# A four-convolution GNN kernel in raw Bass: node passes, edge gather and segmented scan, and the semaphore counts between five engines

A Trainium2 kernel in raw Bass, reviewed for correctness before it was run.

## The reference

~~~python
import numpy as np
import jax
import jax.numpy as jnp
def _softmax(x, axis=-1):
    return jax.nn.softmax(x, axis=axis)
def _gelu(x):
    return jax.nn.gelu(x, approximate=True)
def _silu(x):
    return jax.nn.silu(x)
def _sigmoid(x):
    return jax.nn.sigmoid(x)
def _layernorm(x, axis=-1, eps=1e-05):
    m = jnp.mean(x, axis=axis, keepdims=True)
    v = jnp.var(x, axis=axis, keepdims=True)
    return (x - m) / jnp.sqrt(v + eps)
def _scatter_add(tgt, idx, src, axis=0):
    return tgt.at[idx].add(src)
def _segment_sum(src, seg, n):
    return jax.ops.segment_sum(src, seg, n)
kernel_name = 'mk_gnn_preln_d2_gnn_r8_78eeea'
def setup_inputs(seed: int=0):
    np.random.seed(seed)
    _w = jnp.asarray
    def _rec_inputs():
        import jax
        import jax.numpy as jnp
        _gk = jax.random.key(seed)
        x = -0.0001006 + 1 * jax.random.normal(jax.random.fold_in(_gk, 1), (6250, 96), jnp.float32)
        _s = jax.random.randint(jax.random.fold_in(_gk, 2), (100000,), 0, 6250, jnp.int32)
        _d = jax.random.randint(jax.random.fold_in(_gk, 3), (100000,), 0, 6250, jnp.int32)
        _loop = jnp.arange(6250, dtype=jnp.int32)
        src = jnp.concatenate([_s, _d, _loop])
        dst = jnp.concatenate([_d, _s, _loop])
        _o = jnp.argsort(dst, stable=True)
        src = src[_o]
        dst = dst[_o]
        edge_attr_32 = 0.000196303 + 1.00016 * jax.random.normal(jax.random.fold_in(_gk, 12), (206250, 32), jnp.float32)
        return (x, src, dst, edge_attr_32)
    x, src, dst, edge_attr_32 = _rec_inputs()
    def _L0_gnn_setup():
        import jax, jax.numpy as jnp
        import numpy as np
        N, E = (6250, 100000)
        DIN = DOUT = 96
        DE = 32
        def _egnn_conv(x, src, dst, edge_attr, W_msg, W_edge, W_root, b):
            msg = x[src] @ W_msg + edge_attr @ W_edge
            agg = jax.ops.segment_max(msg, dst, num_segments=x.shape[0])
            agg = jnp.where(jnp.isneginf(agg), 0.0, agg)
            return agg + x @ W_root + b
        key = jax.random.key(seed)
        ks = jax.random.split(key, 10)
        rn = lambda k, sh, sc: jax.random.normal(k, sh, jnp.float32) * sc
        return {'X': rn(ks[0], (N, DIN), 1.0), 'edge_index': jax.random.randint(ks[1], (2, E), 0, N, jnp.int32), 'edge_attr': rn(ks[2], (E, DE), 1.0), 'W1_msg': rn(ks[3], (DIN, DOUT), DIN ** (-0.5)), 'W1_edge': rn(ks[4], (DE, DOUT), DE ** (-0.5)), 'W1_root': rn(ks[5], (DIN, DOUT), DIN ** (-0.5)), 'b1': jnp.zeros((DOUT,), jnp.float32), 'W2_msg': rn(ks[6], (DOUT, DOUT), DOUT ** (-0.5)), 'W2_edge': rn(ks[7], (DE, DOUT), DE ** (-0.5)), 'W2_root': rn(ks[8], (DOUT, DOUT), DOUT ** (-0.5)), 'b2': jnp.zeros((DOUT,), jnp.float32)}
    _L0_gnn_all = _L0_gnn_setup()
    _L0_gnn_in = {k: v for k, v in _L0_gnn_all.items() if k in ('W1_msg', 'W1_edge', 'W1_root', 'b1', 'W2_msg', 'W2_edge', 'W2_root', 'b2')}
    del _L0_gnn_all
    def _L1_gnn_setup():
        import jax, jax.numpy as jnp
        import numpy as np
        N_NODES = 6250
        N_EDGES = 100000
        D_IN = 96
        D_HID = 96
        D_OUT = 96
        def _mean_agg(x, src, dst, n_nodes):
            msg = x[src]
            summed = jax.ops.segment_sum(msg, dst, num_segments=n_nodes)
            deg = jax.ops.segment_sum(jnp.ones((src.shape[0],), x.dtype), dst, num_segments=n_nodes)
            return summed / jnp.maximum(deg, 1.0)[:, None]
        def _sage_conv(x, src, dst, W_self, W_neigh, b):
            agg = _mean_agg(x, src, dst, x.shape[0])
            return x @ W_self + agg @ W_neigh + b
        key = jax.random.key(seed)
        ks = jax.random.split(key, 9)
        s = 0.05
        return {'x': jax.random.normal(ks[0], (N_NODES, D_IN), jnp.float32), 'src': jax.random.randint(ks[1], (N_EDGES,), 0, N_NODES), 'dst': jax.random.randint(ks[2], (N_EDGES,), 0, N_NODES), 'W_self1': jax.random.normal(ks[3], (D_IN, D_HID), jnp.float32) * s, 'W_neigh1': jax.random.normal(ks[4], (D_IN, D_HID), jnp.float32) * s, 'b1': jnp.zeros((D_HID,), jnp.float32), 'W_self2': jax.random.normal(ks[5], (D_HID, D_OUT), jnp.float32) * s, 'W_neigh2': jax.random.normal(ks[6], (D_HID, D_OUT), jnp.float32) * s, 'b2': jnp.zeros((D_OUT,), jnp.float32)}
    _L1_gnn_all = _L1_gnn_setup()
    _L1_gnn_in = {k: v for k, v in _L1_gnn_all.items() if k in ('W_self1', 'W_neigh1', 'b1', 'W_self2', 'W_neigh2', 'b2')}
    del _L1_gnn_all
    return {'x': x, 'src': src, 'dst': dst, 'edge_attr_32': edge_attr_32, 'L0_gnn_W1_msg': _L0_gnn_in['W1_msg'], 'L0_gnn_W1_edge': _L0_gnn_in['W1_edge'], 'L0_gnn_W1_root': _L0_gnn_in['W1_root'], 'L0_gnn_b1': _L0_gnn_in['b1'], 'L0_gnn_W2_msg': _L0_gnn_in['W2_msg'], 'L0_gnn_W2_edge': _L0_gnn_in['W2_edge'], 'L0_gnn_W2_root': _L0_gnn_in['W2_root'], 'L0_gnn_b2': _L0_gnn_in['b2'], 'L1_gnn_W_self1': _L1_gnn_in['W_self1'], 'L1_gnn_W_neigh1': _L1_gnn_in['W_neigh1'], 'L1_gnn_b1': _L1_gnn_in['b1'], 'L1_gnn_W_self2': _L1_gnn_in['W_self2'], 'L1_gnn_W_neigh2': _L1_gnn_in['W_neigh2'], 'L1_gnn_b2': _L1_gnn_in['b2']}
def reference(x, src, dst, edge_attr_32, L0_gnn_W1_msg, L0_gnn_W1_edge, L0_gnn_W1_root, L0_gnn_b1, L0_gnn_W2_msg, L0_gnn_W2_edge, L0_gnn_W2_root, L0_gnn_b2, L1_gnn_W_self1, L1_gnn_W_neigh1, L1_gnn_b1, L1_gnn_W_self2, L1_gnn_W_neigh2, L1_gnn_b2):
    import jax
    import jax.numpy as jnp
    def _L0_gnn_ref(X, edge_index, edge_attr, W1_msg, W1_edge, W1_root, b1, W2_msg, W2_edge, W2_root, b2):
        import jax, jax.numpy as jnp
        import numpy as np
        N, E = (6250, 100000)
        DIN = DOUT = 96
        DE = 32
        def _egnn_conv(x, src, dst, edge_attr, W_msg, W_edge, W_root, b):
            msg = x[src] @ W_msg + edge_attr @ W_edge
            agg = jax.ops.segment_max(msg, dst, num_segments=x.shape[0])
            agg = jnp.where(jnp.isneginf(agg), 0.0, agg)
            return agg + x @ W_root + b
        src, dst = (edge_index[0], edge_index[1])
        c1 = jax.nn.leaky_relu(_egnn_conv(X, src, dst, edge_attr, W1_msg, W1_edge, W1_root, b1))
        c2 = jax.nn.leaky_relu(_egnn_conv(c1, src, dst, edge_attr, W2_msg, W2_edge, W2_root, b2))
        return c2
    def _L1_gnn_ref(x, src, dst, W_self1, W_neigh1, b1, W_self2, W_neigh2, b2):
        import jax, jax.numpy as jnp
        import numpy as np
        N_NODES = 6250
        N_EDGES = 100000
        D_IN = 96
        D_HID = 96
        D_OUT = 96
        def _mean_agg(x, src, dst, n_nodes):
            msg = x[src]
            summed = jax.ops.segment_sum(msg, dst, num_segments=n_nodes)
            deg = jax.ops.segment_sum(jnp.ones((src.shape[0],), x.dtype), dst, num_segments=n_nodes)
            return summed / jnp.maximum(deg, 1.0)[:, None]
        def _sage_conv(x, src, dst, W_self, W_neigh, b):
            agg = _mean_agg(x, src, dst, x.shape[0])
            return x @ W_self + agg @ W_neigh + b
        h = _sage_conv(x, src, dst, W_self1, W_neigh1, b1)
        h = jax.nn.relu(h)
        h = _sage_conv(h, src, dst, W_self2, W_neigh2, b2)
        return h
    edge_index = jnp.stack([src, dst])
    h = jnp.maximum(_layernorm(x, axis=-1), 0.0)
    x = x + _L0_gnn_ref(h, edge_index, edge_attr_32, L0_gnn_W1_msg, L0_gnn_W1_edge, L0_gnn_W1_root, L0_gnn_b1, L0_gnn_W2_msg, L0_gnn_W2_edge, L0_gnn_W2_root, L0_gnn_b2)
    h = jnp.maximum(_layernorm(x, axis=-1), 0.0)
    x = x + _L1_gnn_ref(h, src, dst, L1_gnn_W_self1, L1_gnn_W_neigh1, L1_gnn_b1, L1_gnn_W_self2, L1_gnn_W_neigh2, L1_gnn_b2)
    return x
_drawn_inputs = setup_inputs
def setup_inputs(seed=0):
    import zlib
    import numpy as np
    out = dict(_drawn_inputs(seed))
    spreads = {'L0_gnn_b1': (0.0, 0.305),
     'L0_gnn_b2': (0.0, 0.444),
     'L1_gnn_b1': (0.0, 0.8),
     'L1_gnn_b2': (0.0, 0.308)}
    factors = {}
    for name, (base, spread) in spreads.items():
        noise = np.random.default_rng([zlib.crc32(name.encode()), seed]).standard_normal(out[name].shape)
        drawn = base * np.exp(spread * noise) if base else spread * noise
        out[name] = jnp.asarray(drawn.astype(out[name].dtype))
    for name, factor in factors.items():
        out[name] = (out[name] * factor).astype(out[name].dtype)
    return out
~~~

## The kernel

A first version; none has passed the check yet.

The kernel runs two max-aggregating edge convolutions and two mean-aggregating SAGE convolutions over edges sorted by destination. Node passes 0 and 2 normalise features, and each node pass before a convolution multiplies its features by the message and root weights together. Message rows are then gathered per edge through a DRAM table and reduced with a segmented scan on the Vector engine. The scanned rows go back to DRAM, and the last row of each segment is gathered as the aggregate. All engines run unrolled-by-slot loops, and counting semaphores started with credits let slots be reused.

~~~python
import concourse.bass as bass
from concourse import mybir
from contextlib import ExitStack
N = 6250
D = 96
DA = 32
E = 206250
P = 128
CHUNK = P
CPG = 4
GROUP = CPG * CHUNK
GPI = 4
TURN = GPI * GROUP
TURNS = -(-E // TURN)
EP = TURNS * TURN
CHUNKS = EP // CHUNK
GROUPS = EP // GROUP
B = 10
H = B // 2
NT = -(-N // (B * P)) * B
NTURNS = NT // B
FULL = N // P
REST = N - FULL * P
ZROW = EP
BIG = 3.3895313892515355e38
EPS = 1e-5
CONVS = 4
MAXC = (0, 1)
def gnn_kernel(nc: bass.Bass, x, src_t, dst_t, dst_line, attr_t,
               w_msg1, w_edge1, w_root1, b1, w_msg2, w_edge2, w_root2, b2,
               s_self1, s_neigh1, sb1, s_self2, s_neigh2, sb2, out):
    fp32 = mybir.dt.float32
    bf16 = mybir.dt.bfloat16
    i32 = mybir.dt.int32
    u32 = mybir.dt.uint32
    ALU = mybir.AluOpType
    ACT = mybir.ActivationFunctionType
    ds = bass.ds
    table = nc.dram_tensor("table", (NT * P, D), fp32, kind="Internal").ap()
    scanned_rows = nc.dram_tensor("scanned_rows", (EP + 1, D), fp32, kind="Internal").ap()
    masks = nc.dram_tensor("masks", (2, EP), bf16, kind="Internal").ap()
    ctx = ExitStack()
    with ctx:
        def sb(name, shape, dt=fp32):
            return ctx.enter_context(nc.sbuf_tensor(name, shape, dt))
        def pb(name, shape, dt=fp32):
            return ctx.enter_context(nc.psum_tensor(name, shape, dt))
        def sem(name):
            return ctx.enter_context(nc.semaphore(name))
        ident = sb("ident", [P, P])
        tri = sb("tri", [P, P])
        ones = sb("ones", [P, P])
        iota_i = sb("iota_i", [P, P], i32)
        iota_b = sb("iota_b", [P, P], bf16)
        zbf = sb("zbf", [P, P], bf16)
        zrow = sb("zrow", [1, D])
        w_cat = [sb(f"w_cat{c}", [D, 2 * D]) for c in range(CONVS)]
        w_edge = [sb(f"w_edge{c}", [P, GPI, D]) for c in MAXC]
        bias = [sb(f"bias{c}", [P, D]) for c in range(CONVS)]
        src_i = sb("src_i", [P, CHUNKS], i32)
        dst_i = sb("dst_i", [P, CHUNKS], i32)
        line = sb("line", [P, CHUNKS], i32)
        prev = sb("prev", [P, CHUNKS], i32)
        hi_b = sb("hi_b", [P, CHUNKS], bf16)
        lo_b = sb("lo_b", [P, CHUNKS], bf16)
        mask_max = sb("mask_max", [P, CHUNKS], bf16)
        mask_sum = sb("mask_sum", [P, CHUNKS], bf16)
        hot_lo = sb("hot_lo", [P, GPI * CPG, P], bf16)
        hot_hi = sb("hot_hi", [P, GPI * CPG, NT], bf16)
        idx = sb("idx", [P, GPI, CPG], i32)
        rows = sb("rows", [P, GPI, CPG, D])
        attr = sb("attr", [P, GROUP])
        mask = sb("mask", [D, GPI, GROUP], bf16)
        scan = sb("scan", [D, GPI, GROUP])
        back = sb("back", [P, GPI, CPG * D])
        xs = sb("xs", [P, NT, D])
        root = sb("root", [P, NT, D])
        y = sb("y", [P, NT, D])
        deg = sb("deg", [P, NT])
        nonzero = sb("nonzero", [P, NT])
        inv_deg = sb("inv_deg", [P, NT])
        tot = sb("tot", [P, NT])
        pre = sb("pre", [P, NT])
        endf = sb("endf", [P, NT])
        end_i = sb("end_i", [P, NT], i32)
        part = sb("part", [P, NT], i32)
        part2 = sb("part2", [P, NT], i32)
        end_row = sb("end_row", [P, NT], i32)
        end_idx = sb("end_idx", [P, B], i32)
        agg = sb("agg", [P, B, D])
        feat = sb("feat", [P, B, D])
        tmp = sb("tmp", [P, D])
        stats = sb("stats", [P, 6])
        mv = sb("mv", [P, 2])
        std = sb("std", [P, 1])
        rstd = sb("rstd", [P, 1])
        featT = sb("featT", [D, 2, P])
        msg = sb("msg", [P, B, D])
        epsc = sb("epsc", [P, 1])
        ps_msg = [pb(f"ps_msg{g}", [P, GROUP]) for g in range(GPI)]
        ps_back = [pb(f"ps_back{g}", [P, GROUP]) for g in range(2)]
        ps_deg = pb("ps_deg", [P, GROUP])
        ps_cum = pb("ps_cum", [P, GROUP])
        weights_in = sem("weights_in")
        edges_in = sem("edges_in")
        nodes_in = sem("nodes_in")
        zeroed = sem("zeroed")
        masks_made = sem("masks_made")
        masks_stored = sem("masks_stored")
        pool_const = sem("pool_const")
        dve_step = sem("dve_step")
        hot_made = sem("hot_made")
        hot_used = sem("hot_used")
        deg_made = sem("deg_made")
        deg_copied = sem("deg_copied")
        cum_made = sem("cum_made")
        end_rows_made = sem("end_rows_made")
        idx_staged = sem("idx_staged")
        gathered = [sem(f"gathered{g}") for g in range(GPI)]
        attr_in = sem("attr_in")
        mask_in = [sem(f"mask_in{g}") for g in range(GPI)]
        msgs_made = sem("msgs_made")
        scan_done = sem("scan_done")
        back_made = sem("back_made")
        back_copied = sem("back_copied")
        back_stored = [sem(f"back_stored{g}") for g in range(GPI)]
        end_staged = sem("end_staged")
        agg_in = [sem(f"agg_in{h}") for h in range(2)]
        feat_made = sem("feat_made")
        feat_turned = sem("feat_turned")
        featT_copied = sem("featT_copied")
        prod_made = sem("prod_made")
        msg_copied = sem("msg_copied")
        root_made = sem("root_made")
        table_stored = [sem(f"table_stored{h}") for h in range(2)]
        std_made = sem("std_made")
        var_made = sem("var_made")
        out_made = sem("out_made")
        out_stored = sem("out_stored")
        block = ctx.enter_context(nc.Block())
        W_DMAS = 2 * CONVS + GPI * len(MAXC) + CONVS
        @block.sync
        def _(sp):
            sp.wait_ge(zeroed, 1)
            sp.dma_start(xs[:, 0:FULL, :], x[0:FULL * P, :].rearrange("(t p) d -> p t d", p=P)).then_inc(nodes_in, 16)
            sp.dma_start(xs[0:REST, FULL, :], x[FULL * P:N, :]).then_inc(nodes_in, 16)
            sp.dma_start(line[:, :], dst_line[1:1 + EP].rearrange("(p c) -> p c", p=P)).then_inc(edges_in, 16)
            sp.dma_start(prev[:, :], dst_line[0:EP].rearrange("(p c) -> p c", p=P)).then_inc(edges_in, 16)
            sp.dma_start(src_i[:, :], src_t).then_inc(edges_in, 16)
            sp.dma_start(dst_i[:, :], dst_t).then_inc(edges_in, 16)
            for c, (wm, wr, b) in enumerate([(w_msg1, w_root1, b1), (w_msg2, w_root2, b2),
                                             (s_neigh1, s_self1, sb1), (s_neigh2, s_self2, sb2)]):
                sp.dma_start(w_cat[c][:, 0:D], wm).then_inc(weights_in, 16)
                sp.dma_start(w_cat[c][:, D:2 * D], wr).then_inc(weights_in, 16)
                sp.dma_start(bias[c][:, :], b.rearrange("(a d) -> a d", a=1).to_broadcast([P, D])).then_inc(weights_in, 16)
            for c, we in enumerate([w_edge1, w_edge2]):
                for g in range(GPI):
                    sp.dma_start(w_edge[c][DA * g:DA * g + DA, g, :], we).then_inc(weights_in, 16)
            sp.dma_start(scanned_rows[ZROW:ZROW + 1, :], zrow[0:1, :]).then_inc(masks_stored, 16)
            sp.wait_ge(masks_made, 1)
            sp.dma_start(masks[0, :].rearrange("(p c) -> p c", p=P), mask_max[:, :]).then_inc(masks_stored, 16)
            sp.dma_start(masks[1, :].rearrange("(p c) -> p c", p=P), mask_sum[:, :]).then_inc(masks_stored, 16)
            sp.wait_ge(masks_stored, 48)
            for c in range(CONVS):
                with sp.Fori(0, NTURNS) as i:
                    for h in range(2):
                        sp.wait_ge(msg_copied, (i + c * NTURNS) * B + (h + 1) * H)
                        sp.dma_start(
                            table[ds(i * (B * P) + h * H * P, H * P), :].rearrange("(t p) d -> p t d", p=P),
                            msg[:, h * H:(h + 1) * H, :]).then_inc(table_stored[h], 16)
                with sp.Fori(0, TURNS) as i:
                    for g in range(GPI):
                        if g == 0 and c in MAXC:
                            sp.wait_ge(msgs_made, i * GPI + c * GROUPS + GPI)
                            sp.dma_start(attr[:, :], attr_t[ds(i * P, P), :]).then_inc(attr_in, 16)
                        sp.wait_ge(scan_done, i * GPI + c * GROUPS + g + 1)
                        m = masks[0 if c in MAXC else 1, ds(i * TURN + g * GROUP, GROUP)]
                        sp.dma_start(mask[:, g, :], m.rearrange("(a e) -> a e", a=1).to_broadcast([D, GROUP])).then_inc(mask_in[g], 16)
            sp.wait_ge(out_made, 1)
            sp.dma_start(out[0:FULL * P, :].rearrange("(t p) d -> p t d", p=P), y[:, 0:FULL, :]).then_inc(out_stored, 16)
            sp.dma_start(out[FULL * P:N, :], y[0:REST, FULL, :]).then_inc(out_stored, 16)
            sp.wait_ge(out_stored, 32)
        @block.gpsimd
        def _(pool):
            pool.memset(xs[:, FULL:NT, :], 0.0)
            pool.memset(zrow[:, :], 0.0)
            pool.memset(w_edge[0][:, :, :], 0.0)
            pool.memset(w_edge[1][:, :, :], 0.0)
            pool.memset(scan[:, :, :], 0.0).then_inc(zeroed, 1)
            pool.memset(zbf[:, :], 0.0)
            pool.memset(epsc[:, :], EPS)
            pool.memset(ones[:, :], 1.0)
            pool.memset(ident[:, :], 0.0).then_inc(pool_const, 1)
            pool.wait_ge(pool_const, 1)
            pool.affine_select(out=ident[:, :], in_=ident[:, :], compare_op=ALU.not_equal, fill=1.0,
                               base=0, pattern=[[-1, P]], channel_multiplier=1)
            pool.affine_select(out=tri[:, :], in_=ones[:, :], compare_op=ALU.is_ge, fill=0.0,
                               base=0, pattern=[[1, P]], channel_multiplier=-1)
            pool.iota(iota_i[:, :], pattern=[[1, P]], base=0, channel_multiplier=0).then_inc(pool_const, 1)
            for c in range(CONVS):
                pool.wait_ge(table_stored[0], 16 * NTURNS * (c + 1))
                pool.wait_ge(table_stored[1], 16 * NTURNS * (c + 1))
                with pool.Fori(0, TURNS) as i:
                    for g in range(GPI):
                        n = i * GPI + c * GROUPS + g
                        pool.wait_ge(idx_staged, n + 1)
                        pool.wait_ge(msgs_made, n + 1)
                        pool.wait_ge(table_stored[0], 16 * NTURNS * (c + 1))
                        for k in range(CPG):
                            pool.indirect_dma_start(
                                rows[:, g, k, :], None, table,
                                bass.IndirectOffsetOnAxis(ap=idx[:, g, k:k + 1], axis=0)).then_inc(gathered[g], 16)
                for g in range(GPI):
                    pool.wait_ge(back_stored[g], 16 * TURNS * (c + 1))
                if c == 0:
                    pool.wait_ge(end_rows_made, 1)
                with pool.Fori(0, NTURNS) as i:
                    for h in range(2):
                        for s in range(h * H, (h + 1) * H):
                            n = (i + c * NTURNS) * B + s
                            pool.wait_ge(feat_made, n + 1)
                            pool.tensor_copy(end_idx[:, s:s + 1], end_row[:, ds(i * B + s, 1)]).then_inc(end_staged, 1)
                            pool.wait_ge(end_staged, n + 1)
                            pool.wait_ge(end_rows_made, 1)
                            pool.indirect_dma_start(
                                agg[:, s, :], None, scanned_rows,
                                bass.IndirectOffsetOnAxis(ap=end_idx[:, s:s + 1], axis=0)).then_inc(agg_in[h], 16)
        @block.scalar
        def _(act):
            for c in range(CONVS + 1):
                with act.Fori(0, NTURNS) as i:
                    for s in range(B):
                        n = (i + c * NTURNS) * B + s
                        if c in (0, 2):
                            k = (i + (c // 2) * NTURNS) * B + s
                            act.wait_ge(var_made, k + 1)
                            nc.scalar.activation(std[:, :], mv[:, 1:2], ACT.Sqrt, bias=epsc[:, 0:1]).then_inc(std_made, 1)
                        if c < CONVS:
                            act.wait_ge(feat_turned, n + 1)
                            act.wait_ge(prod_made, n + 1)
                            nc.scalar.copy(featT[:, s % 2, :], ps_msg[s % 2][0:D, 0:P]).then_inc(featT_copied, 1)
                            act.wait_ge(prod_made, n + 3)
                            if s in (0, H):
                                act.wait_ge(table_stored[s // H], (i + c * NTURNS) * 16)
                            nc.scalar.copy(msg[:, s, :], ps_msg[2 + s % 2][:, 0:D]).then_inc(msg_copied, 1)
                if c == CONVS:
                    break
                with act.Fori(0, TURNS) as i:
                    def stage(g):
                        act.wait_ge(gathered[g], (i + c * TURNS) * (16 * CPG))
                        nc.scalar.copy(idx[:, g, :], src_i[:, ds((i * GPI + g) * CPG, CPG)]).then_inc(idx_staged, 1)
                    for g in range(GPI):
                        stage(g)
                    for g in range(GPI):
                        n = i * GPI + c * GROUPS + g
                        act.wait_ge(back_made, n + GPI + 1)
                        act.wait_ge(back_stored[g], (i + c * TURNS) * 16)
                        nc.scalar.copy(back[:, g, :], ps_back[g % 2][:, 0:CPG * D]).then_inc(back_copied, 1)
                        act.wait_ge(back_copied, n + 3)
                        act.dma_start(
                            scanned_rows[ds((i * GPI + g) * GROUP, GROUP), :].rearrange("(p k) d -> p (k d)", k=CPG),
                            back[:, g, :]).then_inc(back_stored[g], 16)
        @block.tensor
        def _(pe):
            pe.sem_inc(msgs_made, GPI)
            pe.sem_inc(back_made, GPI)
            pe.sem_inc(prod_made, 2)
            pe.wait_ge(weights_in, 16 * W_DMAS)
            pe.wait_ge(pool_const, 2)
            for c in range(CONVS):
                with pe.Fori(0, NTURNS) as i:
                    for s in range(B):
                        n = (i + c * NTURNS) * B + s
                        pe.wait_ge(feat_made, n + B + 1)
                        pe.wait_ge(featT_copied, n + 1)
                        nc.tensor.transpose(ps_msg[s % 2][0:D, 0:P], feat[:, s, :], ident[:, :]).then_inc(feat_turned, 1)
                        pe.wait_ge(featT_copied, n + 3)
                        pe.wait_ge(msg_copied, n)
                        pe.wait_ge(root_made, n + 1)
                        nc.tensor.matmul(ps_msg[2 + s % 2][:, 0:2 * D], featT[:, s % 2, :], w_cat[c][:, :],
                                         start=True, stop=True).then_inc(prod_made, 1)
                if c == 0:
                    nc.tensor.matmul(ps_deg[:, 0:NT], zbf[:, :], zbf[:, 0:NT], start=True, stop=False)
                with pe.Fori(0, TURNS) as i:
                    def gather_in(g):
                        n = i * GPI + c * GROUPS + g
                        pe.wait_ge(scan_done, n + 1)
                        if c in MAXC:
                            if g == 0:
                                pe.wait_ge(attr_in, (i + c * TURNS + 1) * 16)
                            nc.tensor.matmul(ps_msg[g][0:D, :], w_edge[c][:, g, :], attr[:, :], start=True, stop=False)
                        pe.wait_ge(gathered[g], (i + c * TURNS + 1) * (16 * CPG))
                        for k in range(CPG):
                            o = ps_msg[g][0:D, k * CHUNK:(k + 1) * CHUNK]
                            if c in MAXC:
                                last = nc.tensor.matmul(o, rows[:, g, k, :], ident[:, :], start=False, stop=k == CPG - 1)
                            else:
                                last = nc.tensor.transpose(o, rows[:, g, k, :], ident[:, :])
                        last.then_inc(msgs_made, 1)
                    def scan_out(g):
                        n = i * GPI + c * GROUPS + g
                        pe.wait_ge(scan_done, n + GPI + 1)
                        pe.wait_ge(back_copied, n + 1)
                        for k in range(CPG):
                            last = nc.tensor.transpose(ps_back[g % 2][:, k * D:(k + 1) * D],
                                                       scan[:, g, k * CHUNK:(k + 1) * CHUNK], ident[0:D, 0:D])
                        last.then_inc(back_made, 1)
                    if c == 0:
                        pe.wait_ge(hot_made, i + 1)
                        for k in range(GPI * CPG):
                            last = nc.tensor.matmul(ps_deg[:, 0:NT], hot_lo[:, k, :], hot_hi[:, k, :], start=False,
                                                    stop=False)
                        last.then_inc(hot_used, 1)
                    for g in range(GPI):
                        gather_in(g)
                        if g >= 1:
                            scan_out(g - 1)
                    scan_out(GPI - 1)
                if c == 0:
                    nc.tensor.matmul(ps_deg[:, 0:NT], zbf[:, :], zbf[:, 0:NT], start=False, stop=True).then_inc(deg_made, 1)
                    pe.wait_ge(deg_copied, 1)
                    nc.tensor.matmul(ps_cum[:, 0:NT], tri[:, :], deg[:, :], start=True, stop=True)
                    nc.tensor.matmul(ps_cum[:, NT:2 * NT], ones[:, :], deg[:, :], start=True, stop=True).then_inc(cum_made, 1)
        @block.vector
        def _(dve):
            steps = [0, 0]
            def link(ins):
                ins.then_inc(dve_step, 1)
                steps[0] += 1
                dve.wait_ge(dve_step, steps[0])
            dve.sem_inc(scan_done, GPI)
            dve.sem_inc(feat_made, B)
            dve.sem_inc(featT_copied, 2)
            dve.sem_inc(msg_copied, 0) if False else None
            dve.wait_ge(edges_in, 64)
            link(nc.vector.tensor_tensor(line[:, :].bitcast(fp32), line[:, :], prev[:, :], ALU.not_equal))
            nc.vector.tensor_scalar(mask_max[:, :], line[:, :].bitcast(fp32), -BIG, None, ALU.mult)
            nc.vector.tensor_scalar(mask_sum[:, :], line[:, :].bitcast(fp32), -1.0, 1.0, ALU.mult, ALU.add).then_inc(masks_made, 1)
            link(nc.vector.tensor_scalar(prev[:, :], dst_i[:, :], 7, None, ALU.logical_shift_right))
            nc.vector.tensor_copy(hi_b[:, :], prev[:, :])
            link(nc.vector.tensor_scalar(line[:, :], dst_i[:, :], P - 1, None, ALU.bitwise_and))
            link(nc.vector.tensor_copy(lo_b[:, :], line[:, :]))
            dve.wait_ge(pool_const, 2)
            link(nc.vector.tensor_copy(iota_b[:, :], iota_i[:, :]))
            dve.wait_ge(nodes_in, 32)
            dve.wait_ge(weights_in, 16 * W_DMAS)
            def node_pass(c):
                links = [0]
                per = {0: 5, 1: 2, 2: 8, 3: 3, 4: 3}[c]
                base = steps[0]
                with dve.Fori(0, NTURNS) as i:
                    def hop(ins, s):
                        ins.then_inc(dve_step, 1)
                        links[0] += 1
                        dve.wait_ge(dve_step, i * (per * B) + base + links[0])
                    for s in range(B):
                        n = (i + c * NTURNS) * B + s
                        t = ds(i * B + s, 1)
                        f = feat[:, s, :]
                        if c < CONVS:
                            dve.wait_ge(feat_turned, n) if False else None
                        if c > 0:
                            h = s // H
                            dve.wait_ge(agg_in[h], (i + (c - 1) * NTURNS) * (16 * H) + 16 * H)
                            r = root[:, t, :].rearrange("p t d -> p (t d)")
                            if c in (1, 2):
                                hop(nc.vector.tensor_tensor(tmp[:, :], agg[:, s, :], r, ALU.add), s)
                            else:
                                hop(nc.vector.tensor_scalar(agg[:, s, :], agg[:, s, :], inv_deg[:, t], None, ALU.mult), s)
                                hop(nc.vector.tensor_tensor(tmp[:, :], agg[:, s, :], r, ALU.add), s)
                        xt = xs[:, t, :].rearrange("p t d -> p (t d)")
                        if c == 1:
                            hop(nc.vector.scalar_tensor_tensor(f, tmp[:, :], 0.01, tmp[:, :], ALU.mult, ALU.max), s)
                        if c == 2:
                            hop(nc.vector.scalar_tensor_tensor(tmp[:, :], tmp[:, :], 0.01, tmp[:, :], ALU.mult, ALU.max), s)
                            hop(nc.vector.tensor_tensor(xt, xt, tmp[:, :], ALU.add), s)
                        if c in (0, 2):
                            k = (i + (c // 2) * NTURNS) * B + s
                            dve.wait_ge(nodes_in, 32)
                            hop(nc.vector.bn_stats(stats[:, :], xt), s)
                            dve.wait_ge(nodes_in, 32)
                            hop(nc.vector.bn_aggr(mv[:, :], stats[:, :]), s)
                            dve.sem_inc(var_made, 1)
                            dve.wait_ge(std_made, k + 1)
                            hop(nc.vector.reciprocal(rstd[:, :], std[:, :]), s)
                            hop(nc.vector.tensor_scalar(tmp[:, :], xt, mv[:, 0:1], rstd[:, 0:1], ALU.subtract, ALU.mult), s)
                            hop(nc.vector.tensor_scalar(f, tmp[:, :], 0.0, None, ALU.max), s)
                        if c == 3:
                            hop(nc.vector.tensor_scalar(f, tmp[:, :], 0.0, None, ALU.max), s)
                        if c == 4:
                            hop(nc.vector.tensor_tensor(y[:, t, :].rearrange("p t d -> p (t d)"), tmp[:, :], xt, ALU.add), s)
                        dve.sem_inc(feat_made, 1)
                        if c < CONVS:
                            dve.wait_ge(prod_made, n + 3)
                            nc.vector.tensor_tensor(root[:, t, :].rearrange("p t d -> p (t d)"),
                                                    ps_msg[2 + s % 2][:, D:2 * D], bias[c][:, :], ALU.add).then_inc(root_made, 1)
                assert links[0] == per * B, (c, links[0])
                steps[0] = base + per * B * NTURNS
            for c in range(CONVS):
                node_pass(c)
                with dve.Fori(0, TURNS) as i:
                    if c == 0:
                        dve.wait_ge(hot_used, i)
                        k0 = i * (GPI * CPG)
                        K = GPI * CPG
                        nc.vector.tensor_tensor(
                            hot_lo[:, :, :],
                            lo_b[:, ds(k0, K)].rearrange("p (k a) -> p k a", a=1).to_broadcast([P, K, P]),
                            iota_b[:, :].rearrange("p (a m) -> p a m", a=1).to_broadcast([P, K, P]), ALU.is_equal)
                        nc.vector.tensor_tensor(
                            hot_hi[:, :, :],
                            hi_b[:, ds(k0, K)].rearrange("p (k a) -> p k a", a=1).to_broadcast([P, K, NT]),
                            iota_b[:, 0:NT].rearrange("p (a m) -> p a m", a=1).to_broadcast([P, K, NT]),
                            ALU.is_equal).then_inc(hot_made, 1)
                    for g in range(GPI):
                        n = i * GPI + c * GROUPS + g
                        dve.wait_ge(mask_in[g], (i + c * TURNS + 1) * 16)
                        dve.wait_ge(msgs_made, n + GPI + 1)
                        dve.wait_ge(back_made, n + 1)
                        dve.wait_ge(scan_done, n + GPI)
                        nc.vector.tensor_tensor_scan(
                            scan[:, g, :], mask[:, g, :], ps_msg[g][0:D, :], scan[:, (g - 1) % GPI, GROUP - 1:GROUP],
                            ALU.add if c in MAXC else ALU.mult,
                            ALU.max if c in MAXC else ALU.add).then_inc(scan_done, 1)
                if c == 0:
                    dve.wait_ge(deg_made, 1)
                    nc.vector.tensor_copy(deg[:, :], ps_deg[:, 0:NT]).then_inc(deg_copied, 1)
                    dve.wait_ge(cum_made, 1)
                    link(nc.vector.tensor_copy(tot[:, :], ps_cum[:, NT:2 * NT]))
                    link(nc.vector.tensor_tensor_scan(pre[:, :], ones[:, 0:NT], tot[:, :], 0.0, ALU.mult, ALU.add))
                    link(nc.vector.tensor_tensor(pre[:, :], pre[:, :], tot[:, :], ALU.subtract))
                    link(nc.vector.tensor_tensor(endf[:, :], ps_cum[:, 0:NT], pre[:, :], ALU.add))
                    link(nc.vector.tensor_scalar(endf[:, :], endf[:, :], -1.0, 0.0, ALU.add, ALU.max))
                    link(nc.vector.tensor_copy(end_i[:, :], endf[:, :]))
                    link(nc.vector.tensor_scalar(part[:, :], end_i[:, :], 9, 9, ALU.logical_shift_right, ALU.logical_shift_left))
                    link(nc.vector.tensor_scalar(part2[:, :], end_i[:, :], P - 1, 2, ALU.bitwise_and, ALU.logical_shift_left))
                    link(nc.vector.tensor_tensor(part[:, :], part[:, :], part2[:, :], ALU.bitwise_or))
                    link(nc.vector.tensor_scalar(part2[:, :], end_i[:, :], 7, CPG - 1, ALU.logical_shift_right, ALU.bitwise_and))
                    link(nc.vector.tensor_tensor(part[:, :], part[:, :], part2[:, :], ALU.bitwise_or))
                    link(nc.vector.tensor_scalar(nonzero[:, :], deg[:, :], 0.0, None, ALU.is_gt))
                    link(nc.vector.tensor_scalar(endf[:, :], part[:, :], -float(ZROW), None, ALU.add))
                    link(nc.vector.tensor_tensor(endf[:, :], endf[:, :], nonzero[:, :], ALU.mult))
                    link(nc.vector.tensor_scalar(end_row[:, :], endf[:, :], float(ZROW), None, ALU.add))
                    link(nc.vector.tensor_scalar(inv_deg[:, :], deg[:, :], 1.0, None, ALU.max))
                    link(nc.vector.reciprocal(inv_deg[:, :], inv_deg[:, :]))
                    dve.sem_inc(end_rows_made, 1)
            node_pass(CONVS)
            dve.sem_inc(out_made, 1)
_INS = ["x", "src_t", "dst_t", "dst_line", "attr_t",
        "L0_gnn_W1_msg", "L0_gnn_W1_edge", "L0_gnn_W1_root", "L0_gnn_b1",
        "L0_gnn_W2_msg", "L0_gnn_W2_edge", "L0_gnn_W2_root", "L0_gnn_b2",
        "L1_gnn_W_self1", "L1_gnn_W_neigh1", "L1_gnn_b1",
        "L1_gnn_W_self2", "L1_gnn_W_neigh2", "L1_gnn_b2"]
def kernel(**inputs):
    import numpy as np
    import concourse.bacc as _bacc
    from concourse import mybir as _mybir
    from concourse.bass_utils import run_bass_kernel_spmd as _run
    a = {k: np.asarray(v) for k, v in inputs.items()}
    src = np.concatenate([a["src"], np.zeros(EP - E, a["src"].dtype)])
    dst = np.concatenate([a["dst"], np.full(EP - E, N, a["dst"].dtype)])
    a["src_t"] = src.reshape(CHUNKS, P).T
    a["dst_t"] = dst.reshape(CHUNKS, P).T
    a["dst_line"] = np.concatenate([np.full(1, -1, dst.dtype), dst])
    attr = np.concatenate([a["edge_attr_32"], np.zeros((EP - E, DA), a["edge_attr_32"].dtype)])
    a["attr_t"] = attr.reshape(TURNS, GPI, GROUP, DA).transpose(0, 1, 3, 2).reshape(TURNS * P, GROUP)
    nc = _bacc.Bacc("TRN2", target_bir_lowering=False, num_devices=1)
    arrays, args = {}, []
    for name in _INS:
        v = np.ascontiguousarray(a[name])
        arrays[f"in_{name}_dram"] = v
        args.append(nc.dram_tensor(f"in_{name}_dram", v.shape, _mybir.dt.from_np(v.dtype), kind="ExternalInput").ap())
    args.append(nc.dram_tensor("out_0_dram", (N, D), _mybir.dt.float32, kind="ExternalOutput").ap())
    gnn_kernel(nc, *args)
    r = _run(nc, [arrays], core_ids=[0])
    return r.results[0]["out_0_dram"]
~~~

## The check

The check is the build for the chip, then a run in the instruction-level simulator with its race detector on. The run must end, and the outputs must be finite and agree with the reference within bounds. The ways it can end:

A. it passes
B. a data race: two accesses to the same memory (SBUF, PSUM or DRAM) that nothing orders, a PSUM bank conflict among them
C. a semaphore race: a wait that different increments can meet, or an increment or clear that is not ordered with a wait and can change what the wait sees
D. deadlock or hang: instructions wait on each other for ever, whether the build finds the cycle, the simulator stops, or the run times out
E. NaN or inf turns up in an output or on the way
F. wrong values: finite, but they differ from the reference by more than the check allows
G. a read of memory that was never written or still holds another tile's data, or an access out of bounds
H. the build refuses the kernel: no space, an operand or instruction that the hardware rules do not allow, or a check of the builder such as low-precision accumulation
I. the chip stops the program with an error

## The review, before the run

**Capacity and setup.** The constants are TURNS=101, EP=206848, GROUPS=404, NT=50, NTURNS=5. SBUF comes to about 155 KB per partition, and the eight PSUM tensors fill the eight banks exactly. `W_DMAS` is 8+8+4=20 and twenty DMAs are issued. `edges_in` reaches 64, `nodes_in` 32 and `masks_stored` 48, each waited on in full. The constants from Pool are ordered by `pool_const` ≥ 2.

**DVE step chain.** The links per tile are 5, 2, 8, 3, 3, which matches `per`, so the `hop` targets are right.

**Numerics.** A segment start gives -BIG + state, then max with the message, and all of it is finite. Padding edges go to node 6250, which is never stored. The degree cumsum through `tri` is inclusive, and all indices stay below 2^24.

**Credits.** The loops use counters that must start above zero.
- PE gives `msgs_made` 4, `back_made` 4, `prod_made` 2.
- DVE gives `scan_done` 4, `feat_made` 10, `featT_copied` 2.
- Nothing else is pre-incremented. `root_made` and `back_copied` start at 0.

**Node pass, first tile (c=0, i=0, s=0, n=0).**
- DVE makes `feat`, and `feat_made` becomes 11.
- PE passes `feat_made` ≥ 11 and `featT_copied` ≥ 1, then transposes.
- ACT passes `prod_made` ≥ 1 and copies `featT`, so `featT_copied` becomes 3.
- PE passes `featT_copied` ≥ 3 and `msg_copied` ≥ 0, then meets `pe.wait_ge(root_made, n + 1)`, which asks for 1.
- The only increment of `root_made` is on DVE's bias add into `root`. That add stands behind `dve.wait_ge(prod_made, n + 3)`, which asks for 3.
- `prod_made` holds 2, and the third increment belongs to the matmul that PE is holding back.

PE waits for DVE and DVE waits for PE. ACT also waits for `prod_made` ≥ 3, SP for `msg_copied` ≥ 5, and Pool for `table_stored`. Nobody can move. With a starting credit of 2, the same wait would mean "tile n-2's root read is done", which suits the two alternating banks. That credit is absent.

**Edge pass.** `back_copied` has the same shape. `scan_out` asks for `pe.wait_ge(back_copied, n + 1)`, so 1 before the first back transpose. ACT increments it only after that transpose. ACT then asks for `act.wait_ge(back_copied, n + 3)` right after its own copy, when the count would be n+1. These are two further cycles with the same cause, reached only if the first were gone.

**End gather into `agg`.** Pool waits `feat_made` ≥ n+1 with n=(i+c*NTURNS)*B+s, but the reader is node pass c+1. For c=0, i=1, s=0 it asks for 11 when 60 is already there. The second trip could therefore overwrite `agg` and `end_idx` while DVE and the first gathers still use them. The count is NTURNS*B=50 too low. This is a real race, but it lies after conv 0.

**PSUM sharing.** ACT reads columns 0:D and DVE columns D:2D of one `ps_msg[2 + s % 2]` bank after the same `prod_made` value, with no order between them. The Trainium skill's PSUM page counts read against read on one bank and quadrant as a collision. Both reads lie behind the first stalled wait.

**Checked and sound.** `rows` is guarded by `msgs_made` n+1, `mask` by `scan_done` n+1, and `scan` by `back_made` n+1. `attr` is guarded by the previous turn's `msgs_made`, and `msg` halves by `table_stored`. `feat` reuse is covered because DVE waits for each tile's product. No unordered access appears before the stall.

**Build risk.** `inv_deg[:, t]` is a pointer scalar at a register offset, and ACT's last node loop (c=4) has an empty body. Neither is plainly illegal.

The least trust goes to `pe.wait_ge(root_made, n + 1)`.

Chances: A 1%, B 4%, C 1%, D 87%, E 0.5%, F 0.5%, G 1%, H 4.5%, I 0.5%.

Forecast: D

## The result

The version deadlocked.

~~~text
DeadlockException: Deadlock detected!
simulate(): machine quiescent with 9 timeline(s) still parked — deadlock:
  core 0 I-1386: parked on SemWait { wait: SyncWait { sync_type: semaphore, id: 138, ant_name: Some("prod_made"), wait_mode: sem_ge_reg, wait_value: None, wait_reg: Some("Activation_tmp_1382") }, receive_overhead_ns: 4 }
  core 0 I-2251: parked on DeviceAcquire { device: Engine { engine: PE, component: WAIT_STAGE }, role: OTHER, parts: DeviceParts { mask: 65535, mode: 0 } }
  core 0 I-2251: parked on SemWait { wait: SyncWait { sync_type: semaphore, id: 140, ant_name: Some("root_made"), wait_mode: sem_ge_reg, wait_value: None, wait_reg: Some("PE_tmp_2242") }, receive_overhead_ns: 29 }
  core 0 I-2253: parked on DeviceAcquire { device: Engine { engine: PE, component: WAIT_STAGE }, role: OTHER, parts: DeviceParts { mask: 65535, mode: 0 } }
  core 0 I-3127: parked on SemWait { wait: SyncWait { sync_type: semaphore, id: 138, ant_name: Some("prod_made"), wait_mode: sem_ge_reg, wait_value: None, wait_reg: Some("DVE_tmp_3122") }, receive_overhead_ns: 11 }
  core 0 I-412: parked on SemWait { wait: SyncWait { sync_type: semaphore, id: 141, ant_name: Some("table_stored0"), wait_mode: sem_ge_imm, wait_value: Some(80), wait_reg: None }, receive_overhead_ns: 8 }
  core 0 I-5160: parked on SemWait { wait: SyncWait { sync_type: semaphore, id: 139, ant_name: Some("msg_copied"), wait_mode: sem_ge_reg, wait_value: None, wait_reg: Some("SP_tmp_91") }, receive_overhead_ns: 0 }
  Core 0: PE waits for DVE, DVE waits for PE.
  The program has branches, so an instruction said to be still to come may never run.
  Core 0: PE is stuck at I-2251 (Matmult, kernel.py:280): root_made (Sem140) is 0 and must be >= 1. DVE I-3125 (TensorTensor, kernel.py:395) would add 1, but comes 1 instruction after I-3127, where DVE is stuck; 39 more instructions would add to it.
  Core 0: DVE is stuck at I-3127 (RegisterAlu, just before kernel.py:395): prod_made (Sem138) is 2 and must be >= 3. PE I-2251 (Matmult, kernel.py:280) would add 1, but PE is stuck at it; 39 more instructions would add to it.
  Core 0: PL is stuck at I-412 (EventSemaphore, just after kernel.py:199): table_stored0 (Sem141) is 0 and must be >= 80. SP I-100 (DMACopy, kernel.py:168) would add 16, but comes 1 instruction after I-5160, where SP is stuck; 3 more instructions would add to it.
[cut]
~~~

## The repair

A later version passed the same check. Against the failing version:

~~~diff
--- before.py
+++ after.py
@@ -133,6 +133,8 @@
         msg_copied = sem("msg_copied")
         root_made = sem("root_made")
         table_stored = [sem(f"table_stored{h}") for h in range(2)]
+        pool_passed = sem("pool_passed")
+        dve_passed = sem("dve_passed")
         std_made = sem("std_made")
         var_made = sem("var_made")
         out_made = sem("out_made")
@@ -164,7 +166,7 @@
             for c in range(CONVS):
                 with sp.Fori(0, NTURNS) as i:
                     for h in range(2):
-                        sp.wait_ge(msg_copied, (i + c * NTURNS) * B + (h + 1) * H)
+                        sp.wait_ge(msg_copied, (i + c * NTURNS) * B + (h + 1) * H + 2)
                         sp.dma_start(
                             table[ds(i * (B * P) + h * H * P, H * P), :].rearrange("(t p) d -> p t d", p=P),
                             msg[:, h * H:(h + 1) * H, :]).then_inc(table_stored[h], 16)
@@ -205,7 +207,7 @@
                         n = i * GPI + c * GROUPS + g
                         pool.wait_ge(idx_staged, n + 1)
                         pool.wait_ge(msgs_made, n + 1)
-                        pool.wait_ge(table_stored[0], 16 * NTURNS * (c + 1))
+                        pool.sem_inc(pool_passed, 1)
                         for k in range(CPG):
                             pool.indirect_dma_start(
                                 rows[:, g, k, :], None, table,
@@ -216,12 +218,13 @@
                     pool.wait_ge(end_rows_made, 1)
                 with pool.Fori(0, NTURNS) as i:
                     for h in range(2):
+                        pool.wait_ge(agg_in[h], (i + c * NTURNS) * (16 * H))
                         for s in range(h * H, (h + 1) * H):
                             n = (i + c * NTURNS) * B + s
-                            pool.wait_ge(feat_made, n + 1)
+                            pool.wait_ge(feat_made, n + NT + 1)
                             pool.tensor_copy(end_idx[:, s:s + 1], end_row[:, ds(i * B + s, 1)]).then_inc(end_staged, 1)
                             pool.wait_ge(end_staged, n + 1)
-                            pool.wait_ge(end_rows_made, 1)
+                            pool.sem_inc(pool_passed, 1)
                             pool.indirect_dma_start(
                                 agg[:, s, :], None, scanned_rows,
                                 bass.IndirectOffsetOnAxis(ap=end_idx[:, s:s + 1], axis=0)).then_inc(agg_in[h], 16)
@@ -275,9 +278,11 @@
                         pe.wait_ge(featT_copied, n + 1)
                         nc.tensor.transpose(ps_msg[s % 2][0:D, 0:P], feat[:, s, :], ident[:, :]).then_inc(feat_turned, 1)
                         pe.wait_ge(featT_copied, n + 3)
-                        pe.wait_ge(msg_copied, n)
+                        pe.wait_ge(msg_copied, n + 1)
                         pe.wait_ge(root_made, n + 1)
-                        nc.tensor.matmul(ps_msg[2 + s % 2][:, 0:2 * D], featT[:, s % 2, :], w_cat[c][:, :],
+                        nc.tensor.matmul(ps_msg[2 + s % 2][:, 0:D], featT[:, s % 2, :], w_cat[c][:, 0:D],
+                                         start=True, stop=True)
+                        nc.tensor.matmul(ps_back[s % 2][:, 0:D], featT[:, s % 2, :], w_cat[c][:, D:2 * D],
                                          start=True, stop=True).then_inc(prod_made, 1)
                 if c == 0:
                     nc.tensor.matmul(ps_deg[:, 0:NT], zbf[:, :], zbf[:, 0:NT], start=True, stop=False)
@@ -331,7 +336,9 @@
             dve.sem_inc(scan_done, GPI)
             dve.sem_inc(feat_made, B)
             dve.sem_inc(featT_copied, 2)
-            dve.sem_inc(msg_copied, 0) if False else None
+            dve.sem_inc(back_copied, 2)
+            dve.sem_inc(msg_copied, 2)
+            dve.sem_inc(root_made, 2)
             dve.wait_ge(edges_in, 64)
             link(nc.vector.tensor_tensor(line[:, :].bitcast(fp32), line[:, :], prev[:, :], ALU.not_equal))
             nc.vector.tensor_scalar(mask_max[:, :], line[:, :].bitcast(fp32), -BIG, None, ALU.mult)
@@ -357,8 +364,6 @@
                         n = (i + c * NTURNS) * B + s
                         t = ds(i * B + s, 1)
                         f = feat[:, s, :]
-                        if c < CONVS:
-                            dve.wait_ge(feat_turned, n) if False else None
                         if c > 0:
                             h = s // H
                             dve.wait_ge(agg_in[h], (i + (c - 1) * NTURNS) * (16 * H) + 16 * H)
@@ -376,9 +381,9 @@
                             hop(nc.vector.tensor_tensor(xt, xt, tmp[:, :], ALU.add), s)
                         if c in (0, 2):
                             k = (i + (c // 2) * NTURNS) * B + s
-                            dve.wait_ge(nodes_in, 32)
+                            dve.sem_inc(dve_passed, 1)
                             hop(nc.vector.bn_stats(stats[:, :], xt), s)
-                            dve.wait_ge(nodes_in, 32)
+                            dve.sem_inc(dve_passed, 1)
                             hop(nc.vector.bn_aggr(mv[:, :], stats[:, :]), s)
                             dve.sem_inc(var_made, 1)
                             dve.wait_ge(std_made, k + 1)
@@ -393,7 +398,7 @@
                         if c < CONVS:
                             dve.wait_ge(prod_made, n + 3)
                             nc.vector.tensor_tensor(root[:, t, :].rearrange("p t d -> p (t d)"),
-                                                    ps_msg[2 + s % 2][:, D:2 * D], bias[c][:, :], ALU.add).then_inc(root_made, 1)
+                                                    ps_back[s % 2][:, 0:D], bias[c][:, :], ALU.add).then_inc(root_made, 1)
                 assert links[0] == per * B, (c, links[0])
                 steps[0] = base + per * B * NTURNS
             for c in range(CONVS):
~~~

## Which parts matter

Each of these was run through the same check:

- the repair without its part at lines 360 to 361 (from `if c < CONVS:`) of the failing version: passed the check
- only the part of the repair at lines 278 to 334 (from `pe.wait_ge(msg_copied, n)`) of the failing version: failed with a data race ("PsumBankConflict: PSUM bank conflict (core 0): DVE READ(ps_msg2) and the earlier Activation READ(ps_msg2) both use PSUM bank 2, partitions 0-31, and nothing orders them: the earlier instruction is Activation instruction #3 and engine DVE is only synchronized with Activation instructions through #2. Two engines may not access one 2048-byte PSUM bank within the same 32-partition quadrant at the same time, reads included and whether or not their bytes overlap (here partitions 0-127 on Activation and 0-127 on DVE): the bank is one single-ported RAM per parti")
- the repair without its part at lines 167 to 208 (from `sp.wait_ge(msg_copied, (i + c * NTURNS) * B + (h + 1) * H)`) of the failing version: read memory that it had not written, or went out of bounds ("RuntimeError: Attempt to read data for sbuf tensor msg (id: 61) accessed memory that's partially uninitialized")
- the repair without its part at lines 219 to 224 (from `for s in range(h * H, (h + 1) * H):`) of the failing version: failed with a data race ("RaceCondition: Single-core race (core 0) / WRITE(end_idx) without proper synchronization with prior op READ(end_idx) that updates agg_in0 to 16, but this WRITE only waited on agg_in0 >= 0. / Prior Instruction I-514 :  PL DMACopy out=[dt.float32@agg_set:[[960, 128], [1, 96]]] in=[dt.float32@scanned_rows_set:[[96, 206849], [1, 96]], dt.int32@end_idx_set:[[10, 128], [1, 1]], R[Pool_last_index_512]] queue=qPoolDynamic mode=Copy oob_is_err=True cce_op=AluOpType.bypass single_packet=False ant_dge_precooked=False  update:S[agg_in0]+=16")
- the repair without its part at lines 379 to 396 (from `dve.wait_ge(nodes_in, 32)`) of the failing version: failed with a data race ("PsumBankConflict: PSUM bank conflict (core 0): DVE READ(ps_msg2) and the earlier Activation READ(ps_msg2) both use PSUM bank 2, partitions 0-31, and nothing orders them: the earlier instruction is Activation instruction #3 and engine DVE is only synchronized with Activation instructions through #2. Two engines may not access one 2048-byte PSUM bank within the same 32-partition quadrant at the same time, reads included and whether or not their bytes overlap (here partitions 0-127 on Activation and 0-127 on DVE): the bank is one single-ported RAM per parti")
- only the part of the repair at lines 136 to 136 (from `std_made = sem("std_made")`) of the failing version: deadlocked, as before

## Why

**The fault.** PE and DVE wait for each other on the first tile of the first node pass (c=0, i=0, s=0, so n=0).

On PE, the code order is:
- `pe.wait_ge(root_made, n + 1)`
- the message matmul, which carries `.then_inc(prod_made, 1)`

On DVE, the code order is:
- `dve.wait_ge(prod_made, n + 3)`
- the bias add into `root`, which carries `.then_inc(root_made, 1)`

`prod_made` starts at 2 through `pe.sem_inc(prod_made, 2)`, so DVE's 3 means the product of tile 0. `root_made` gets no such start, so PE's 1 means the `root` add of tile 0. That add needs the matmul PE is holding back.

The tool states both halves. PE has "root_made (Sem140) is 0 and must be >= 1" and DVE has "prod_made (Sem138) is 2 and must be >= 3". ACT is parked on `prod_made`, SP on `msg_copied`, and Pool on `table_stored0` at 80, which is 16 × 5. All three wait behind that pair.

**What cures it.** By counting, the line is `dve.sem_inc(root_made, 2)`; no run isolates it. With it, `root_made` ≥ n+1 means n-1 real adds, so tiles 0 to n-2 are read. Tile n-2 is the previous user of the bank chosen by `s % 2`. This is a cure: the wait still protects the bank.

The run with only the part at lines 278 to 334 holds the new starts and the split matmul. It gets past this deadlock and stops on a PSUM bank conflict instead. The run with only the new semaphore declarations still deadlocks.

`dve.sem_inc(back_copied, 2)` sits in the same part. Without it PE would ask for 1 before the first back transpose, and ACT copies only after that transpose. No run isolates it.

**Later faults, independent of the deadlock.**
- ACT reads columns 0:D and DVE reads D:2D of one bank, unordered. The cure is to send the root product to `ps_back[s % 2]` and have DVE read it there. The repair without lines 379 to 396 reports exactly this conflict.
- The end gather waited `feat_made` n+1, which is 50 too low. The repair without lines 219 to 224 races on `end_idx`. The part changes the wait to `n + NT + 1` and adds an `agg_in` wait. By counting, the first already implies the second, because DVE waits `agg_in` before it raises `feat_made`. Neither line was run alone.

**A change that follows from the repair.** `msg_copied` also starts at 2 now, so SP's wait needs `+ 2`. Without it, SP's first 5 would mean three copies, and a store of five slots reads unwritten ones. The repair without lines 167 to 208 shows that uninitialised read of `msg`. The start is not needed to break the cycle: the old `pe.wait_ge(msg_copied, n)` asked for tile n-1's copy. ACT already makes that copy ahead of the `featT` copy PE waits for. Keeping `msg_copied` as it was, with SP unchanged, would be smaller (not run).

**No part in it.** The dead `if c < CONVS:` lines: the repair also passes with them left in. Nothing in the code waits on `pool_passed` or `dve_passed`. They replace waits that had already been met earlier, and they were only removed together with other changes, so the runs do not settle whether they serve any purpose.

## On a chip

A chip would hang too: PE and DVE each hold back every further increment the other waits for, and no timing changes that. This rests on the code and on the Trainium skill's page "Debugging Trainium Hangs", which lists unsatisfiable semaphore waits as a cause of hangs; no chip run is shown.

## The review in hindsight

The review was right, and on the exact lines. The deciding step was to list which semaphores start above zero and then walk tile n=0 with real values. That gave `root_made` 0 against 1 and `prod_made` 2 against 3, the numbers the tool printed. It also named the credit of 2 that the repair adds.

Two further findings were borne out once the deadlock was out of the way. The ACT and DVE reads of one bank came back as the bank conflict. The end gather's wait, called 50 too low, came back as the race on `end_idx`, and the repair adds `NT`, which is 50. Both were correctly placed behind the stall, so they did not pull the forecast towards B.

The `back_copied` cycles it described are consistent with the repair's `dve.sem_inc(back_copied, 2)`, but no run shows them alone. No real flaw stands out.

## What to carry to other kernels

When waits are written against counters with a starting credit, list every semaphore with its start value and walk the first trip of each engine: a slot-reuse wait of n+1 on a counter that starts at 0 asks for tile n itself, and a credit equal to the number of slots makes it ask for the slot's previous user. Adding a credit changes the meaning of every other wait on that semaphore, so recount each and move those written for the old start (ACT's `back_copied` n+3 already assumed the credit and stayed); here the store on SP read unwritten slots when its wait was left as it was. After a deadlock is cured, expect the faults it hid: check two engines' reads of one PSUM bank, and loops whose wait is already met from an earlier pass.
